# A change to a kernel

A Trainium2 kernel in raw Bass. Each change is traced through the code before it is run; then its result is given, and at the end why.

## The inputs

From the reference program:

~~~python
kernel_name = 'mk_conv_seq_d2_conv_nchw128_9ff37a'
~~~

The reference program's inputs, by name, type and shape:

~~~text
x: float32 [16, 128, 56, 56]
L0_conv_pos_w: float32 [128, 1, 3, 3]
L0_conv_pos_b: float32 [128]
L0_conv_ln1_g: float32 [128]
L0_conv_ln1_b: float32 [128]
L0_conv_qkv_w: float32 [128, 384]
L0_conv_qkv_b: float32 [384]
L0_conv_lepe_w: float32 [128, 1, 5, 5]
L0_conv_lepe_b: float32 [128]
L0_conv_wo_w: float32 [128, 128]
L0_conv_wo_b: float32 [128]
L0_conv_ln2_g: float32 [128]
L0_conv_ln2_b: float32 [128]
L0_conv_mlp_w1: float32 [128, 384]
L0_conv_mlp_b1: float32 [384]
L0_conv_mlp_w2: float32 [384, 128]
L0_conv_mlp_b2: float32 [128]
L1_conv_conv_w: float32 [128, 128, 3, 3]
L1_conv_conv_b: float32 [128]
L1_conv_gn_w: float32 [128]
L1_conv_gn_b: float32 [128]
L1_conv_in_proj_w: float32 [64, 16]
L1_conv_conv1d_w: float32 [32, 1, 4]
L1_conv_conv1d_b: float32 [32]
L1_conv_x_proj_w: float32 [33, 32]
L1_conv_dt_proj_w: float32 [32, 1]
L1_conv_dt_proj_b: float32 [32]
L1_conv_A_log: float32 [32, 16]
L1_conv_D: float32 [32]
L1_conv_out_proj_w: float32 [16, 32]
~~~

## The kernel

This version passes the check below. Parts that the changes do not touch are left out, as marked.

~~~python
from contextlib import ExitStack
import concourse.bass as bass
from concourse import mybir
FP32 = mybir.dt.float32
BF16 = mybir.dt.bfloat16
U32 = mybir.dt.uint32
ALU = mybir.AluOpType
ACT = mybir.ActivationFunctionType
AXX = mybir.AxisListType.X
IMGS, C, H, W = 16, 128, 56, 56
PIX = H * W
NWIN, WS = 7, 8
WPIX = WS * WS
P2 = NWIN * NWIN
STRIP = WS * W
# ... lines 16 to 19 left out
T, K, DI, NS, G = 8, 16, 32, 16, 4
# ... lines 21 to 23 left out
ONE = 1
TOK = T * C
HALF = NS // 2
NB = IMGS // G
EPS_LN, EPS_GN = 1e-6, 1e-5
_V = {}
def _columns():
    at = 0
# ... lines 32 to 38 left out
def layer0(nc, d, x3_dram, ys_dram):
    ctx = ExitStack()
    with ctx:
        def sb(name, shape, dt=FP32):
            return ctx.enter_context(nc.sbuf_tensor(name, shape, dt))
        sems = []
        def sem(name):
            sems.append(ctx.enter_context(nc.semaphore(name)))
            return sems[-1]
        bank = [ctx.enter_context(nc.psum_tensor(f"bank{i}", [C, 512], FP32)) for i in range(8)]
        vec = sb("vec", [C, NV])
        ident = sb("ident", [C, C])
# ... lines 51 to 89 left out
        VSLOTS = 4
# ... lines 91 to 93 left out
        on = sb("on", [C, 2, C])
        hid = sb("hid", [C, 2, MLP, STRIP])
        s_gate = sem("s_gate")
# ... lines 97 to 127 left out
        s_o = sem("s_o")
# ... lines 129 to 152 left out
        LQ = 3
        LROWS = H // (LQ + 1)
        LEPES = LEPE_TAPS * LQ
        LEAD, BODY = 5, 8
# ... lines 157 to 257 left out
        def _(act):
# ... lines 259 to 277 left out
            def window(b, w, par, i=None):
# ... lines 279 to 286 left out
                if i is None or i < NW:
# ... lines 288 to 291 left out
                    for hp in range(2):
                        nc.scalar.activation(prob[:, u, hp], bank[u][:, 256 * hp:256 * hp + 256], ACT.Exp,
                                             bias=nmax[:, u, hp:hp + 1], accum_out=psums[:, u, hp:hp + 1]
                                             ).then_inc(s_p, 1)
            with act.Fori(0, NB) as bq:
                with act.Fori(0, G) as bg:
# ... lines 298 to 310 left out
                    for j in range(2):
                        nc.scalar.activation(qw[:, j], bank[0][:, j * 64:j * 64 + P2], ACT.Identity,
                                             bias=fb[:, j:j + 1], scale=1.0 / WPIX).then_inc(s_qwe, 1)
                    for w in range(LEAD):
                        window(b, w, w % 2, w)
                    def tap_multiply(dy, dx):
# ... lines 317 to 319 left out
                        nc.scalar.activation(product(dx), vpad[:, bass.ds(dy + LQ * LROWS, LROWS), dx:dx + W], ACT.Copy,
                                             scale=vec[:, bass.ds(dy * 5 + dx + _V["lepe_w"][0], 1)]).then_inc(s_lm, 1)
# ... lines 322 to 337 left out
                    for s in range(SN):
                        for j in range(MLP):
# ... lines 340 to 342 left out
                            nc.scalar.activation(hid[:, s % 2, j], bank[3 + j][:, 0:STRIP], ACT.Gelu,
                                                 bias=fb[:, 3 + j:4 + j]).then_inc(s_g, 1)
# ... lines 345 to 349 left out
                    for s in range(SN):
                        act.wait_ge(s_cv, ONE + b * SN + s + 1)
                        p = bank[s % 2]
                        at = s * STRIP
                        lo, up = slice(0, 64), slice(64, 128)
                        n = STRIP if s < SN - 1 else STRIP - WPIX
                        nc.scalar.activation(ysb[lo, at:at + n], p[lo, 0:n], ACT.Identity, bias=v("conv_b", rows=lo))
                        if n < STRIP:
                            nc.scalar.activation(ysb[up, 0:WPIX], p[lo, n:STRIP], ACT.Identity,
                                                 bias=v("conv_b", rows=lo))
                        nc.scalar.activation(ysb[up, WPIX + at:WPIX + at + STRIP], p[up, 0:STRIP], ACT.Identity,
                                             bias=v("conv_b", rows=up)).then_inc(s_ys, 1)
# ... lines 362 to 366 left out
        def _(dve):
# ... lines 368 to 377 left out
            def lepe(b, dy, dx, part):
                src = vpad[:, bass.ds(dy + part * LROWS, LROWS), dx:dx + W]
                dst = oacc[:, part * LROWS:(part + 1) * LROWS, :]
# ... lines 381 to 419 left out
            with dve.Fori(0, NB) as bq:
                with dve.Fori(0, G) as bg:
# ... lines 422 to 486 left out
                    def residual(s):
                        dve.wait_ge(s_wo, ONE + b * SN + s + 1)
                        xs = x1[:, WS * s:WS * (s + 1), :].rearrange("c y x -> c (y x)")
                        nc.vector.scalar_tensor_tensor(out=xs, in0=bank[6 + s % 2][:, 0:STRIP], scalar=v("wo_b"),
                                                       in1=xs, op0=ALU.add, op1=ALU.add).then_inc(s_x2, 1)
# ... lines 492 to 500 left out
                    for s in range(SN):
# ... lines 502 to 504 left out
                        nc.vector.scalar_tensor_tensor(out=xs, in0=bank[6 + s % 2][:, 0:STRIP], scalar=v("mb2"),
                                                       in1=xs, op0=ALU.add, op1=ALU.add).then_inc(s_x3, 1)
        @block.tensor
        def _(pe):
# ... lines 509 to 518 left out
            with pe.Fori(0, NB) as bq:
                with pe.Fori(0, G) as bg:
# ... lines 521 to 572 left out
                    def window(w, par, slot, at, i=None):
# ... lines 574 to 591 left out
                        if i is None or 2 <= i <= NW + 1:
                            u = par
                            pe.wait_ge(s_pte, ONE + n - 1)
                            pe.wait_ge(s_vs[slot], ONE + 16 * TOPK * (b * len(range(slot, NW, VSLOTS)) + at))
                            if i is None or i >= 4:
                                pe.wait_ge(s_on, ONE + n - 3)
                            for hp in range(2):
                                for c in range(2):
                                    m = nc.tensor.matmul(bank[4 + u][:, 64 * hp:64 * hp + 64], pT[:, u, 2 * hp + c],
                                                         vsel[:, slot, c, 64 * hp:64 * hp + 64],
                                                         start=(c == 0), stop=(c == 1))
                            m.then_inc(s_o, 1)
                        if i is None or 1 <= i <= NW:
                            u = (par + 1) % 2
                            pe.wait_ge(s_p, ONE + 2 * n)
                            if i is None or i >= 3:
                                pe.wait_ge(s_pte, ONE + n - 2)
                            for hp in range(2):
                                for c in range(2):
                                    m = nc.tensor.transpose(bank[2 + u][:, C * (2 * hp + c):C * (2 * hp + c + 1)],
                                                            prob[:, u, hp, C * c:C * (c + 1)], ident[:, :])
# ... lines 613 to 615 left out
                    pe.sem_inc(s_gate, 1)
# ... lines 617 to 624 left out
                    def project(s):
                        if s >= 2:
                            pe.wait_ge(s_x2, ONE + b * SN + s - 1)
                        nc.tensor.matmul(bank[6 + s % 2][:, 0:STRIP], wo[:, :], strip_of(oacc, s),
                                         start=True, stop=False)
                        nc.tensor.matmul(bank[6 + s % 2][:, 0:STRIP], wo[:, :],
                                         att[:, NWIN * s:NWIN * (s + 1), :].rearrange("c w (y x) -> c y w x", y=WS),
                                         start=False, stop=True).then_inc(s_wo, 1)
# ... lines 633 to 635 left out
                    project(0)
                    project(1)
                    cen(0, 1)
                    for s in range(SN):
                        if s + 2 < SN:
                            project(s + 2)
# ... lines 642 to 663 left out
                    for s in range(SN):
# ... lines 665 to 667 left out
                        for k, (dy, dx) in enumerate(PTAPS):
# ... lines 669 to 672 left out
def sequences(nc, d, ys_dram, xr_dram):
    ctx = ExitStack()
    with ctx:
        def sb(name, shape, dt=FP32):
            return ctx.enter_context(nc.sbuf_tensor("b_" + name, shape, dt))
        sems = []
        def sem(name):
            sems.append(ctx.enter_context(nc.semaphore("b_" + name)))
            return sems[-1]
        acc = ctx.enter_context(nc.psum_tensor("b_acc", [C, TOK], FP32))
# ... lines 683 to 702 stand in the diff
        xc = sb("xc", [C, 2, T, C])
        zs = sb("zs", [C, 2, T, C])
        pre = sb("pre", [C, TOK])
# ... lines 706 to 712 stand in the diff
        bcs = sb("bcs", [3 * G * HALF, 2, 4, TOK], BF16)
# ... lines 714 to 724 stand in the diff
        s_yc = sem("yc")
        s_yr = sem("yr")
        s_t = sem("t")
        s_te = sem("te")
        s_x = sem("x")
        s_xe = sem("xe")
        s_z = sem("z")
        s_ze = sem("ze")
        s_d = sem("d")
        s_pre = sem("pre")
        s_el = sem("el")
# ... lines 736 to 746 stand in the diff
        s_st = sem("st")
        s_yd = sem("yd")
        s_y = sem("y")
        s_ym = sem("ym")
        s_o = sem("o")
        s_oe = sem("oe")
        s_os = sem("os")
        def v(name, i=0, n=1):
            at = _V[name][0] + i
            return vec[:, at:at + n]
# ... lines 757 to 777 stand in the diff
                for i in range(2):
# ... lines 779 to 788 stand in the diff
                             (wbc, "xp_bc"), (wout, "w_out"), (pickf, "pick")):
                sp.dma_start(dst[:, :], d[src]).then_inc(s_w, 16)
            sp.dma_start(wtap[:, :, :], d["taps"]).then_inc(s_w, 16)
# ... lines 792 to 798 stand in the diff
                                     ).then_inc(s_bcs, 16)
            def store(n):
                sp.wait_ge(s_oe, ONE + n + 1)
                sp.dma_start(xr_dram[bass.ds(n, 1)].rearrange("a c g p -> c (a g) p"), xo[:, :, :]).then_inc(s_os, 16)
            load(0)
            sp.wait_ge(s_yr, ONE + 1)
            load(1)
            split(0, 0)
            def body(n, par):
                if before_end(n, 2):
                    sp.wait_ge(s_yr, ONE + n + 2)
# ... lines 810 to 816 stand in the diff
            chunks(sp, body)
            store(NCH - 1)
            sp.wait_ge(s_os, ONE + 16 * NCH)
        @block.gpsimd
# ... lines 821 to 862 stand in the diff
            act.preload_act_table_set("natural_log_exp_and_others")
# ... lines 864 to 923 stand in the diff
                        act.wait_ge(s_st, ONE + 2 * STEPS * n - 2 * STEPS + STEPS * (h + 1))
                for i in states:
                    nc.scalar.activation(dA[:, h, i, :], dt[:, C:TOK], ACT.Exp,
                                         scale=negA[:, HALF * h + i:HALF * h + i + 1]).then_inc(s_a, 1)
            def evac(n):
                act.wait_ge(s_o, ONE + n + 1)
                act.wait_ge(s_os, ONE + 16 * n)
# ... lines 931 to 970 stand in the diff
            dve.wait_ge(s_w, ONE + 16 * N_W)
            nc.vector.memset(wze[:, :, :], 0.0).then_inc(s_p1, 1)
            dve.wait_ge(s_p1, ONE + 1)
            for i in range(5):
                nc.vector.tensor_tensor(out=wtap[:, i], in0=wtap[:, i], in1=wx[:, :], op=ALU.mult)
            nc.vector.tensor_copy(wze[0:64, 0], wz[0:64, :])
            nc.vector.tensor_copy(wze[64:128, 1], wz[64:128, :])
            nc.vector.tensor_scalar(out=diag_d[:, :], in0=ident[:, :], scalar1=v("D"), scalar2=None, op0=ALU.mult)
            nc.vector.tensor_tensor(out=wdt[:, :], in0=wdt[:, :], in1=dtw[:, :], op=ALU.mult).then_inc(s_p1, 1)
            def front(n):
# ... lines 981 to 1007 stand in the diff
                        dve.wait_ge(s_st, ONE + 2 * STEPS * n + STEPS * h + j)
                    now = hh[:, h, :, C * t:C * (t + 1)]
                    if j % 2 == 0:
                        nc.vector.tensor_tensor(out=tmp[:, :, :], in0=dA[:, h, :, C * (t - 1):C * t],
                                                in1=hh[:, h, :, C * (t - 1):C * t], op=ALU.mult).then_inc(s_st, 1)
                    else:
                        nc.vector.tensor_tensor(out=now, in0=tmp[:, :, :], in1=now, op=ALU.add).then_inc(s_st, 1)
                    for f in between.get(j, ()):
# ... lines 1016 to 1038 stand in the diff
            pe.wait_ge(s_w, ONE + 16 * N_W)
            pe.wait_ge(s_p1, ONE + 2)
            pe.wait_ge(s_p2, ONE + 2)
            def turn(n):
# ... lines 1043 to 1049 stand in the diff
                                            ident[:, :])
                m.then_inc(s_t, 1)
            def pairs(out, w, shift, start, stop):
                m = 4 - shift
                return nc.tensor.matmul(out[:, C * shift:], w, yT[:, 0:m, :].rearrange("c q m -> c (q m)"),
                                        start=start, stop=stop)
            def conv_even(n, k):
                if k == 0:
                    pe.wait_ge(s_te, ONE + n + 1)
                    pe.wait_ge(s_ze, ONE + 2 * n)
                m = pairs(misc[1], wtap[:, 4 - k], k, k == 0, k == 2)
                if k == 2:
                    m.then_inc(s_x, 1)
            def conv_odd(n, k):
                m = pairs(misc[0], wtap[:, 1 - k], k, k == 0, k == 1)
                if k == 1:
                    m.then_inc(s_x, 1)
            def steps(n, par, h):
                pe.wait_ge(s_xe, ONE + 2 * n + 2)
                nc.tensor.matmul(misc[1 - h][:, :], wdt[:, :],
                                 xc[:, par, 4 * h:4 * h + 4, :].rearrange("c t m -> c (t m)"),
                                 start=True, stop=True).then_inc(s_d, 1)
            def bc(n, par, h):
                pe.wait_ge(s_pre, ONE + 2 * n + h + 1)
# ... lines 1074 to 1093 stand in the diff
                    pe.wait_ge(s_ym, ONE + n)
                m = nc.tensor.matmul(acc[:, HT * j:HT * (j + 1)], diag_d[:, :],
                                     xc[:, par, 4 * j:4 * j + 4, :].rearrange("c t m -> c (t m)"),
                                     start=True, stop=False)
                if j == 1:
# ... lines 1099 to 1123 stand in the diff
            for k in range(2):
                conv_odd(0, k)
            for h in range(2):
                steps(0, 0, h)
# ... lines 1128 to 1191 stand in the diff
        def sb(name, shape, dt=FP32):
            return ctx.enter_context(nc.sbuf_tensor("c_" + name, shape, dt))
        sems = []
        def sem(name):
            sems.append(ctx.enter_context(nc.semaphore("c_" + name)))
            return sems[-1]
# ... lines 1198 to 1212 left out
        s_gate = sem("gate")
        s_w = sem("w")
        s_x = [sem("x0"), sem("x1")]
        s_st = sem("st")
# ... lines 1217 to 1233 left out
        def _(sp):
# ... lines 1235 to 1251 left out
        def _(pool):
            for x in sems:
                pool.sem_inc(x, ONE)
            pool.sem_inc(s_res, FREE)
            for x in s_out:
                pool.sem_inc(x, 32)
        @block.tensor
        def _(pe):
            pe.wait_ge(s_w, ONE + 16 * N_W)
            def body(b, q, g, u):
                pe.wait_ge(s_st, ONE + STATS * (b + 1))
# ... lines 1263 to 1265 left out
        def _(act):
# ... lines 1267 to 1272 left out
            def body(b, q, g, u):
                act.preload_act_table_set("natural_log_exp_and_others")
                act.wait_ge(s_m, ONE + 2 * b + 2)
                nc.scalar.activation(rs[:, u], var[:, u], ACT.Ln, bias=eps[:, 0:1], scale=-1.0).then_inc(s_ln, 1)
                act.wait_ge(s_ln, ONE + 2 * b + 1)
                nc.scalar.activation(rs[:, u], rs[:, u], ACT.Exp, scale=-0.5).then_inc(s_ln, 1)
# ... lines 1279 to 1287 left out
        def _(dve):
            dve.wait_ge(s_w, ONE + 16 * N_W)
            nc.vector.memset(eps[:, :], EPS_GN)
            def body(b, q, g, u):
                dve.wait_ge(s_x[u], ONE + 16 * LOADS * (2 * q + g // 2 + 1))
                for j in range(7):
                    nc.vector.bn_stats(out=stats[:, u, j, :], in_=xr[:, u, STRIP * j:STRIP * (j + 1)]
                                       ).then_inc(s_st, 1)
                dve.wait_ge(s_st, ONE + STATS * b + 7)
                dve.sem_inc(s_gate, 1)
                nc.vector.bn_aggr(out=mv[:, u], in_=stats[:, u].rearrange("c j k -> c (j k)")).then_inc(s_st, 1)
                dve.wait_ge(s_st, ONE + STATS * b + 8)
                nc.vector.scalar_tensor_tensor(out=mv[:, u, 1:2], in0=mv[:, u, 0:1], scalar=mv[:, u, 0:1],
                                               in1=mv[:, u, 1:2], op0=ALU.mult, op1=ALU.add).then_inc(s_st, 1)
# ... lines 1302 to 1308 left out
                nc.vector.tensor_tensor(out=sc[:, u], in0=rs[:, u], in1=v("gn_w"), op=ALU.mult).then_inc(s_sc, 1)
# ... lines 1310 to 1327 left out
def kernel(**inputs):
# ... lines 1329 to 1351 left out
    wx, wz = np.zeros((2, G, K, G, DI), f32), np.zeros((2, G, K, G, DI), f32)
# ... lines 1353 to 1357 left out
    pick = np.zeros((3, G, HALF, HALF, G, DI), f32)
    cw = a[L1 + "conv1d_w"][:, 0, :]
    for g in range(G):
# ... lines 1361 to 1369 left out
        for m in range(4):
            at = 1 + NS * (m // 2) + HALF * (m % 2)
# ... lines 1372 to 1397 left out
~~~

## The check

Each version is built for the chip and then run in the instruction-level simulator with its race detector on. The run must end, and the outputs must be finite and agree with the reference within bounds. A version can fail by a data race, a semaphore race, a deadlock, NaN or inf, wrong values, a read of memory that it has not written, or a refusal by the build. The simulator fills memory that was never written with NaN and refuses most reads of bytes that still belong to an earlier tile.

## Change 1, to the kernel above

~~~diff
--- before.py
+++ after.py
@@ -683,20 +683,20 @@
         rep = [ctx.enter_context(nc.psum_tensor(f"b_rep{i}", [C, TOK], FP32)) for i in range(2)]
         misc = [ctx.enter_context(nc.psum_tensor(f"b_misc{i}", [C, 512], FP32)) for i in range(2)]
         NCH = NB * CHUNKS
+        CREPS = 3
         HT = TOK // 2
         vec = sb("vec", [C, NV])
         ident = sb("ident", [C, C])
         diag_d = sb("diag_d", [C, C])
         negA = sb("negA", [C, NS])
-        wx = sb("wx", [C, C])
         wz = sb("wz", [C, C])
         wtap = sb("wtap", [C, 5, C])
         wze = sb("wze", [C, 2, C])
         wdt = sb("wdt", [C, C])
-        dtw = sb("dtw", [C, C])
         wbc = sb("wbc", [C, C])
         wout = sb("wout", [C, G * K])
         pick = sb("pick", [3 * G * HALF, HALF, C], BF16)
+        nident = sb("nident", [C, C], BF16)
         yc = sb("yc", [C, G, CPX])
         yr = sb("yr", [C, T, G, K])
         yT = sb("yT", [C, 4, C])
@@ -706,7 +706,6 @@
         sp_ = sb("sp", [C, TOK])
         dt = pre
         uu = sb("uu", [C, TOK])
-        bcf = sb("bcf", [C, TOK])
         hi = sb("hi", [C, TOK], BF16)
         mid = sb("mid", [C, TOK], BF16)
         lo = sb("lo", [C, TOK], BF16)
@@ -714,11 +713,11 @@
         dA = sb("dA", [C, 2, HALF, TOK - C])
         hh = sb("hh", [C, 2, HALF, TOK])
         tmp = sb("tmp", [C, HALF, C])
-        crep = sb("crep", [C, 2, TOK])
+        wx, dtw = tmp[:, 0], tmp[:, 1]
+        crep = sb("crep", [C, CREPS, TOK])
         ym = sb("ym", [C, TOK])
         pickf = ym[0:3 * G * HALF, :]
         xo = sb("xo", [C, G, CPX])
-        s_gate = sem("gate")
         s_w = sem("w")
         s_p1 = sem("p1")
         s_p2 = sem("p2")
@@ -736,11 +735,14 @@
         s_dt = sem("dt")
         s_u = sem("u")
         s_bc = sem("bc")
-        s_bce = sem("bce")
-        s_sp = sem("spl")
+        s_hi = sem("hi")
+        s_nhi = sem("nhi")
+        s_mid = sem("mid")
+        s_nmid = sem("nmid")
+        s_lo = sem("lo")
         s_bcs = sem("bcs")
         s_rep = sem("rep")
-        s_use = [sem("use0"), sem("use1")]
+        s_use = sem("use")
         s_ce = sem("ce")
         s_pm = sem("pm")
         s_a = sem("a")
@@ -757,21 +759,37 @@
         N_W = 10
         STEPS = 2 * (T - 1)
         block = ctx.enter_context(nc.Block())
-        def early(n):
-            return isinstance(n, int) and n < 2
         POOLED = (1, 3, 5, 6, 7)
-        def base_b(n, h):
-            return 0 if h == 0 and isinstance(n, int) and n == 0 else 32 * n - 8 + 16 * h
-        def base_c(n, h):
-            if h == 1 and isinstance(n, int) and n == NCH - 1:
-                return 32 * NCH - 8
-            return 32 * n + 16 * (1 + h)
-        def half_b(n, h):
-            return 0 if h == 0 and isinstance(n, int) and n == 0 else 16 * n - 4 + 8 * h
-        def half_c(n, h):
-            return 16 * NCH - 4 if h == 1 and isinstance(n, int) and n == NCH - 1 else 16 * n + 8 * (1 + h)
-        def products(n, h, q):
-            return len(POOLED) * (2 * n + h) + q
+        DIRECT = (0, 2, 4)
+        SLOTS = (("p", 0), ("p", 1), ("p", 2), ("b", 0), ("b", 1), ("b", 2), ("b", 3), ("b", 4), ("p", 3), ("b", 5),
+                 ("b", 6), ("b", 7), ("p", 4), ("d", 0), ("d", 1), ("d", 2))
+        AHEAD = 3
+        NP, ND = len(POOLED), len(DIRECT)
+        SUMMED = (1, 3, 0, 5, 2, 6, 4, 7)
+        def is_first(n):
+            return isinstance(n, int) and n == 0
+        def is_last(n):
+            return isinstance(n, int) and n == NCH
+        def before_end(n, left):
+            return not isinstance(n, int) or n + left < NCH
+        def held(n, h):
+            if is_first(n) and h == 0:
+                return [s for s, (kind, _) in enumerate(SLOTS) if kind == "b"]
+            if is_last(n):
+                return [s for s, (kind, _) in enumerate(SLOTS) if kind != "b"]
+            return list(range(len(SLOTS)))
+        def made(n, h, s):
+            before = 0 if is_first(n) and h == 0 else 32 * n + 16 * h - 8
+            return ONE + before + held(n, h).index(s) + 1
+        def taken(n, h, s):
+            before = 0 if is_first(n) and h == 0 else (HALF + ND) * (2 * n + h) - ND
+            return ONE + before + len([x for x in held(n, h) if x <= s and SLOTS[x][0] != "p"])
+        def copied(n, h, q):
+            return ONE + NP * (2 * n + h - 1) + q + 1
+        def pooled(n, h, q):
+            return ONE + NP * (2 * n + h - 1) + q + 1
+        def all_b(n, h):
+            return taken(n, h, SLOTS.index(("b", HALF - 1)))
         def chunks(eng, body):
             body(0, 0)
             with eng.Fori(0, (NCH - 4) // 2) as k:
@@ -779,10 +797,6 @@
                     body(k * 2 + i + 1, (i + 1) % 2)
             for n in range(NCH - 3, NCH):
                 body(n, n % 2)
-        def is_first(n):
-            return isinstance(n, int) and n == 0
-        def before_end(n, left):
-            return not isinstance(n, int) or n + left < NCH
         @block.sync
         def _(sp):
             for dst, src in ((vec, "vecs"), (ident, "ident"), (wx, "wx"), (wz, "wz"), (wdt, "xp_dt"), (dtw, "dt_w"),
@@ -792,7 +806,7 @@
             def load(n):
                 sp.dma_start(yc[:, :, :], ys_dram[bass.ds(n, 1)].rearrange("a c g p -> c (a g) p")).then_inc(s_yc, 16)
             def split(n, par):
-                sp.wait_ge(s_sp, ONE + 4 * n + 4)
+                sp.wait_ge(s_lo, ONE + 2 * n + 2)
                 for part, src in enumerate((hi, mid, lo)):
                     for m in range(4):
                         sp.dma_start(bcs[32 * part:32 * part + 32, par, m, :], src[32 * m:32 * m + 32, :]
@@ -810,7 +824,7 @@
                     load(n + 2)
                 if before_end(n, 1):
                     if not is_first(n):
-                        sp.wait_ge(s_rep, ONE + base_c(n - 1, 1) + HALF)
+                        sp.wait_ge(s_rep, made(n, 0, SLOTS.index(("d", ND - 1))))
                     split(n + 1, 1 - par)
                 if not is_first(n):
                     store(n - 1)
@@ -821,42 +835,21 @@
         def _(pool):
             for x in sems:
                 pool.sem_inc(x, ONE)
-            def reorder(n):
-                pool.wait_ge(s_yc, ONE + 16 * n + 16)
-                pool.wait_ge(s_t, ONE + n)
-                pool.sem_inc(s_gate, 1)
-                nc.gpsimd.tensor_copy(yr[:, :, :, :], yc[:, :, :].rearrange("c g (t k) -> c t g k", k=K)
-                                      ).then_inc(s_yr, 1)
-            def front(n, par):
-                pool.wait_ge(s_sp, ONE + 4 * n + 1)
-                nc.gpsimd.tensor_tensor(out=bcf[:, :], in0=bcf[:, :], in1=hi[:, :], op=ALU.subtract).then_inc(s_sp, 1)
-                pool.wait_ge(s_sp, ONE + 4 * n + 3)
-                nc.gpsimd.tensor_tensor(out=lo[:, :], in0=bcf[:, :], in1=mid[:, :], op=ALU.subtract).then_inc(s_sp, 1)
-                pool.wait_ge(s_dt, ONE + n + 1)
-                if not is_first(n):
-                    for x in s_use:
-                        pool.wait_ge(x, ONE + half_b(n - 1, 1) + HALF // 2)
-                nc.gpsimd.tensor_tensor(out=uu[:, :], in0=dt[:, :], in1=xc[:, par].rearrange("c t m -> c (t m)"),
-                                        op=ALU.mult).then_inc(s_u, 1)
-            def states_out(n, h):
-                pool.wait_ge(s_st, ONE + 2 * STEPS * n + STEPS * (h + 1))
+            def products(n, h):
+                half = 1 - h
+                done = 2 * n + h
+                pool.wait_ge(s_st, ONE + STEPS * done)
                 for q, i in enumerate(POOLED):
-                    pool.wait_ge(s_ce, ONE + products(n, h, q) + 1)
-                    now = hh[:, h, i, :]
-                    nc.gpsimd.tensor_tensor(out=now, in0=crep[:, (h + q) % 2, :], in1=now, op=ALU.mult).then_inc(s_pm, 1)
-            reorder(0)
-            front(0, 0)
-            reorder(1)
+                    pool.wait_ge(s_ce, copied(n, h, q))
+                    now = hh[:, half, i, :]
+                    nc.gpsimd.tensor_tensor(out=now, in0=crep[:, q % CREPS, :], in1=now, op=ALU.mult
+                                            ).then_inc(s_pm, 1)
             def body(n, par):
                 if not is_first(n):
-                    states_out(n - 1, 1)
-                if before_end(n, 1):
-                    front(n + 1, 1 - par)
-                states_out(n, 0)
-                if before_end(n, 2):
-                    reorder(n + 2)
+                    products(n, 0)
+                products(n, 1)
             chunks(pool, body)
-            states_out(NCH - 1, 1)
+            products(NCH, 0)
         @block.scalar
         def _(act):
             act.wait_ge(s_w, ONE + 16 * N_W)
@@ -864,60 +857,63 @@
             nc.scalar.activation(negA[:, :], v("alog", 0, NS), ACT.Exp).then_inc(s_p2, 1)
             act.wait_ge(s_p2, ONE + 1)
             nc.scalar.activation(negA[:, :], negA[:, :], ACT.Copy, scale=-1.0)
+            nc.scalar.activation(nident[:, :], ident[:, :], ACT.Copy, scale=-1.0)
             nc.scalar.activation(pick[:, :, :].rearrange("k n c -> k (n c)"), pickf[:, :], ACT.Copy).then_inc(s_p2, 1)
             act.wait_ge(s_p2, ONE + 2)
+            def reorder(n):
+                act.wait_ge(s_yc, ONE + 16 * n + 16)
+                act.wait_ge(s_t, ONE + n)
+                nc.scalar.activation(yr[:, :, :, :], yc[:, :, :].rearrange("c g (t k) -> c t g k", k=K), ACT.Copy
+                                     ).then_inc(s_yr, 1)
             def turned(n):
                 act.wait_ge(s_t, ONE + n + 1)
                 nc.scalar.activation(yT[:, :, :].rearrange("c q m -> c (q m)"), misc[0][:, :], ACT.Copy).then_inc(s_te, 1)
             def copy_c(n, h, q):
-                i = POOLED[q]
-                act.wait_ge(s_rep, ONE + base_c(n, h) + i + 1)
-                if not (is_first(n) and h == 0 and q < 2):
-                    act.wait_ge(s_pm, ONE + products(n, h, q) - 1)
-                nc.scalar.activation(crep[:, (h + q) % 2, :], rep[i % 2][:, :], ACT.Copy).then_inc(s_ce, 1)
-                act.wait_ge(s_ce, ONE + products(n, h, q) + 1)
-                act.sem_inc(s_use[i % 2], 1)
-            def front(n, par, copy=lambda q: None):
+                slot = SLOTS.index(("p", q))
+                act.wait_ge(s_rep, made(n, h, slot))
+                if q >= CREPS:
+                    act.wait_ge(s_pm, pooled(n, h, q - CREPS))
+                elif not (is_first(n) and h == 1):
+                    act.wait_ge(s_pm, pooled(n, h, q) - NP + (NP - 1 - q) // CREPS * CREPS)
+                nc.scalar.activation(crep[:, q % CREPS, :], rep[slot % 2][:, :], ACT.Copy).then_inc(s_ce, 1)
+            def convolved(n, par):
                 for h in range(2):
                     act.wait_ge(s_x, ONE + 2 * n + h + 1)
-                    if h == 0 and not early(n):
+                    if h == 0 and not (isinstance(n, int) and n < 2):
                         act.wait_ge(s_yd, ONE + n - 1)
                     nc.scalar.activation(xc[:, par, h:T:2, :], misc[1 - h][:, :].rearrange("c (q m) -> c q m", m=C),
                                          ACT.Silu, bias=v("c1b")).then_inc(s_xe, 1)
+            def stepped(n):
                 for h in range(2):
-                    copy(h)
                     act.wait_ge(s_d, ONE + 2 * n + h + 1)
                     if h == 0:
                         act.wait_ge(s_u, ONE + n)
                     nc.scalar.activation(pre[:, HT * h:HT * (h + 1)], misc[1 - h][:, :], ACT.Identity, bias=v("dtb")
                                          ).then_inc(s_pre, 1)
-                for h in range(2):
-                    for q in ((2,), (3, 4))[h]:
-                        copy(q)
-                    act.wait_ge(s_bc, ONE + 2 * n + h + 1)
-                    if h == 0:
-                        act.wait_ge(s_sp, ONE + 4 * n)
-                    nc.scalar.activation(bcf[:, HT * h:HT * (h + 1)], misc[1 - h][:, :], ACT.Copy).then_inc(s_bce, 1)
-                act.wait_ge(s_bce, ONE + 2 * n + 2)
-                act.wait_ge(s_bcs, ONE + 16 * 12 * n)
-                nc.scalar.activation(hi[:, :], bcf[:, :], ACT.Copy).then_inc(s_sp, 1)
-                act.wait_ge(s_pre, ONE + 2 * n + 2)
-                nc.scalar.activation(sp_[:, :], pre[:, :], ACT.Abs).then_inc(s_el, 1)
-                act.preload_act_table_set("natural_log_exp_and_others")
-                act.wait_ge(s_el, ONE + 3 * n + 1)
-                nc.scalar.activation(sp_[:, :], sp_[:, :], ACT.Exp, scale=-1.0).then_inc(s_el, 1)
-                act.wait_ge(s_el, ONE + 3 * n + 2)
-                nc.scalar.activation(sp_[:, :], sp_[:, :], ACT.Ln, bias=1.0).then_inc(s_el, 1)
-                act.wait_ge(s_sp, ONE + 4 * n + 2)
-                nc.scalar.activation(mid[:, :], bcf[:, :], ACT.Copy).then_inc(s_sp, 1)
+            def part(n, h, dst, ready, done):
+                act.wait_ge(ready, ONE + 2 * n + h + 1)
+                if h == 0:
+                    act.wait_ge(s_bcs, ONE + 16 * 12 * n)
+                nc.scalar.activation(dst[:, HT * h:HT * (h + 1)], misc[1 - h][:, :], ACT.Copy).then_inc(done, 1)
+            def softplus(n, k):
+                if k == 0:
+                    act.wait_ge(s_pre, ONE + 2 * n + 2)
+                    act.wait_ge(s_dt, ONE + n)
+                    nc.scalar.activation(sp_[:, :], pre[:, :], ACT.Abs).then_inc(s_el, 1)
+                elif k == 1:
+                    act.wait_ge(s_el, ONE + 3 * n + 1)
+                    nc.scalar.activation(sp_[:, :], sp_[:, :], ACT.Exp, scale=-1.0).then_inc(s_el, 1)
+                else:
+                    act.wait_ge(s_el, ONE + 3 * n + 2)
+                    nc.scalar.activation(sp_[:, :], sp_[:, :], ACT.Ln, bias=1.0).then_inc(s_el, 1)
             def gates(n, par):
                 for h in range(2):
                     act.wait_ge(s_z, ONE + 2 * n + h + 1)
-                    if h == 0 and not early(n):
+                    if h == 0 and not (isinstance(n, int) and n < 2):
                         act.wait_ge(s_ym, ONE + n - 1)
                     nc.scalar.activation(zs[:, par, h:T:2, :], misc[h][:, :].rearrange("c (q m) -> c q m", m=C),
                                          ACT.Silu).then_inc(s_ze, 1)
-            def decay(n, h, states=range(HALF)):
+            def decay(n, h, states):
                 if 0 in states:
                     act.wait_ge(s_dt, ONE + n + 1)
                     if not is_first(n):
@@ -931,40 +927,64 @@
                 nc.scalar.activation(xo[:, :, :].rearrange("c g (t k) -> c t g k", t=T),
                                      misc[1][:, :].rearrange("c (t g k) -> c t g k", t=T, g=G), ACT.Copy
                                      ).then_inc(s_oe, 1)
+            def exp_set():
+                act.preload_act_table_set("natural_log_exp_and_others")
+            reorder(0)
             turned(0)
-            front(0, 0)
-            decay(0, 0)
+            convolved(0, 0)
+            stepped(0)
+            exp_set()
+            for k in range(3):
+                softplus(0, k)
+            for dst, ready, done in ((hi, s_bc, s_hi), (mid, s_nhi, s_mid), (lo, s_nmid, s_lo)):
+                for h in range(2):
+                    part(0, h, dst, ready, done)
+            reorder(1)
+            decay(0, 0, range(HALF))
             gates(0, 0)
             def body(n, par):
                 first, more = is_first(n), before_end(n, 1)
-                act.preload_act_table_set("natural_log_exp_and_others")
+                exp_set()
                 decay(n, 1, range(3))
                 if more:
                     turned(n + 1)
-                decay(n, 1, range(3, HALF))
-                copy = (lambda q: None) if first else (lambda q: copy_c(n - 1, 1, q))
+                if not first:
+                    copy_c(n, 0, 3)
+                decay(n, 1, range(3, 6))
+                if not first:
+                    copy_c(n, 0, 4)
+                decay(n, 1, range(6, HALF))
                 if more:
-                    front(n + 1, 1 - par, copy)
-                else:
-                    for q in range(len(POOLED)):
-                        copy(q)
-                copy_c(n, 0, 0)
-                if more:
-                    decay(n + 1, 0, range(2))
-                copy_c(n, 0, 1)
+                    convolved(n + 1, 1 - par)
+                    stepped(n + 1)
+                    exp_set()
+                    for h in range(2):
+                        part(n + 1, h, hi, s_bc, s_hi)
+                    for k in range(3):
+                        softplus(n + 1, k)
+                    for h in range(2):
+                        part(n + 1, h, mid, s_nhi, s_mid)
+                    for h in range(2):
+                        part(n + 1, h, lo, s_nmid, s_lo)
+                for q in range(AHEAD):
+                    copy_c(n, 1, q)
+                for q in range(AHEAD, NP):
+                    copy_c(n, 1, q)
                 if not first:
                     evac(n - 1)
-                for q in range(2, 4):
-                    if more:
-                        decay(n + 1, 0, range(2 * q - 2, 2 * q))
-                    copy_c(n, 0, q)
-                copy_c(n, 0, 4)
+                if before_end(n, 2):
+                    reorder(n + 2)
                 if more:
-                    decay(n + 1, 0, range(6, 8))
                     gates(n + 1, 1 - par)
+                    exp_set()
+                    decay(n + 1, 0, range(4))
+                for q in range(AHEAD):
+                    copy_c(n + 1, 0, q)
+                if more:
+                    decay(n + 1, 0, range(4, HALF))
             chunks(act, body)
-            for q in range(len(POOLED)):
-                copy_c(NCH - 1, 1, q)
+            for q in range(AHEAD, NP):
+                copy_c(NCH, 0, q)
             evac(NCH - 1)
         @block.vector
         def _(dve):
@@ -981,27 +1001,33 @@
                 dve.wait_ge(s_el, ONE + 3 * n + 3)
                 nc.vector.scalar_tensor_tensor(out=dt[:, :], in0=pre[:, :], scalar=0.0, in1=sp_[:, :], op0=ALU.max,
                                                op1=ALU.add).then_inc(s_dt, 1)
+            def inputs(n, par):
+                dve.wait_ge(s_dt, ONE + n + 1)
+                dve.wait_ge(s_xe, ONE + 2 * n + 2)
+                nc.vector.tensor_tensor(out=uu[:, :], in0=dt[:, :], in1=xc[:, par].rearrange("c t m -> c (t m)"),
+                                        op=ALU.mult).then_inc(s_u, 1)
             def gate(n, par):
                 dve.wait_ge(s_y, ONE + NS * n + NS)
                 dve.wait_ge(s_ze, ONE + 2 * n + 2)
+                if not is_first(n):
+                    dve.wait_ge(s_o, ONE + n)
                 nc.vector.tensor_tensor(out=ym[:, :], in0=acc[:, :], in1=zs[:, par].rearrange("c t m -> c (t m)"),
                                         op=ALU.mult).then_inc(s_ym, 1)
-            ADDED = (0, 2, 1, 4, 3, 5, 6, 7)
             def states_in(n, h, i):
-                dve.wait_ge(s_rep, ONE + base_b(n, h) + i + 1)
+                slot = SLOTS.index(("b", i))
+                dve.wait_ge(s_rep, made(n, h, slot))
                 if not is_first(n):
-                    dve.wait_ge(s_y, ONE + NS * n - NS + HALF * h + ADDED.index(i) + 1)
-                nc.vector.tensor_tensor(out=hh[:, h, i, :], in0=rep[i % 2][:, :], in1=uu[:, :], op=ALU.mult
-                                        ).then_inc(s_use[i % 2], 1)
-            def states_out(n, h, i):
-                dve.wait_ge(s_rep, ONE + base_c(n, h) + i + 1)
-                nc.vector.tensor_tensor(out=hh[:, h, i, :], in0=rep[0][:, :], in1=hh[:, h, i, :], op=ALU.mult
-                                        ).then_inc(s_use[0], 1)
-            BETWEEN = ((0, 1), (2, 4), (4, 8))
+                    dve.wait_ge(s_y, ONE + NS * n - NS + HALF * h + SUMMED.index(i) + 1)
+                nc.vector.tensor_tensor(out=hh[:, h, i, :], in0=rep[slot % 2][:, :], in1=uu[:, :], op=ALU.mult
+                                        ).then_inc(s_use, 1)
+            def states_out(n, h, q):
+                slot = SLOTS.index(("d", q))
+                now = hh[:, 1 - h, DIRECT[q], :]
+                dve.wait_ge(s_rep, made(n, h, slot))
+                nc.vector.tensor_tensor(out=now, in0=rep[slot % 2][:, :], in1=now, op=ALU.mult).then_inc(s_use, 1)
             def recur(n, h, between):
                 dve.wait_ge(s_a, ONE + NS * n + HALF * (h + 1))
-                for x in s_use:
-                    dve.wait_ge(x, ONE + half_b(n, h) + HALF // 2)
+                dve.wait_ge(s_use, all_b(n, h))
                 for j in range(STEPS):
                     t = j // 2 + 1
                     if j > 0:
@@ -1016,23 +1042,29 @@
                         f()
                 dve.wait_ge(s_st, ONE + 2 * STEPS * n + STEPS * (h + 1))
             front(0)
+            inputs(0, 0)
             def body(n, par):
                 dve.wait_ge(s_u, ONE + n + 1)
                 for i in range(HALF):
                     states_in(n, 0, i)
-                recur(n, 0, {} if is_first(n) else
-                      {j: [lambda i=i: states_out(n - 1, 1, i)] for i, j in BETWEEN})
+                if not is_first(n):
+                    states_out(n, 0, 0)
+                    states_out(n, 0, 1)
+                recur(n, 0, {} if is_first(n) else {0: [lambda: states_out(n, 0, 2)]})
                 for i in range(HALF):
                     states_in(n, 1, i)
-                between = {j: [lambda i=i: states_out(n, 0, i)] for i, j in BETWEEN}
                 if not is_first(n):
-                    between[0] = [lambda: gate(n - 1, 1 - par)]
+                    gate(n - 1, 1 - par)
+                states_out(n, 1, 0)
+                states_out(n, 1, 1)
+                between = {0: [lambda: states_out(n, 1, 2)]}
                 if before_end(n, 1):
                     between[2] = [lambda: front(n + 1)]
+                    between[4] = [lambda: inputs(n + 1, 1 - par)]
                 recur(n, 1, between)
             chunks(dve, body)
-            for i, j in BETWEEN:
-                states_out(NCH - 1, 1, i)
+            for q in range(ND):
+                states_out(NCH, 0, q)
             gate(NCH - 1, (NCH - 1) % 2)
         @block.tensor
         def _(pe):
@@ -1043,7 +1075,6 @@
                 pe.wait_ge(s_yr, ONE + n + 1)
                 if not is_first(n):
                     pe.wait_ge(s_ze, ONE + 2 * n - 1)
-                pe.sem_inc(s_gate, 1)
                 for q in range(4):
                     m = nc.tensor.transpose(misc[0][:, C * q:C * (q + 1)],
                                             yr[:, 2 * q:2 * q + 2].rearrange("c b g k -> c (b g k)"),
@@ -1074,20 +1105,44 @@
                 nc.tensor.matmul(misc[1 - h][:, :], wbc[:, :],
                                  xc[:, par, 4 * h:4 * h + 4, :].rearrange("c t m -> c (t m)"),
                                  start=True, stop=True).then_inc(s_bc, 1)
+            def less(n, h, src, taken_, done):
+                pe.wait_ge(taken_, ONE + 2 * n + h + 1)
+                nc.tensor.matmul(misc[1 - h][:, :], nident[:, :], src[:, HT * h:HT * (h + 1)], start=False, stop=True,
+                                 skip_group_check=True).then_inc(done, 1)
             def gates(n, h, projected):
                 if h == 1 and projected:
                     pe.wait_ge(s_oe, ONE + n - 1)
                 else:
-                    pe.wait_ge(s_bce, ONE + 2 * n + 2)
+                    pe.wait_ge(s_lo, ONE + 2 * n + 2)
                 pairs(misc[h], wze[:, h], 0, True, True).then_inc(s_z, 1)
-            def repeat(n, par, c, h, i):
-                if not c and h == 0 and i == 0:
-                    pe.wait_ge(s_bcs, ONE + 192 * n + 192)
-                if not (is_first(n) and c == 0 and h == 0 and i < 2):
-                    pe.wait_ge(s_use[i % 2], ONE + (half_c if c else half_b)(n, h) + i // 2)
+            def repeat(n, par, h, s):
+                if s not in held(n, h):
+                    return
+                kind, q = SLOTS[s]
+                here = held(n, h)
+                if kind == "b":
+                    i, of, block_ = q, par, h
+                    if h == 0 and q == 0:
+                        pe.wait_ge(s_bcs, ONE + 192 * n + 192)
+                else:
+                    i = (POOLED if kind == "p" else DIRECT)[q]
+                    of, block_ = (par if h == 1 else 1 - par), 2 + (1 - h)
+                prior = [x for x in here if x < s and x % 2 == s % 2]
+                if prior:
+                    at, was = (n, h), prior[-1]
+                elif is_first(n) and h == 0:
+                    at = None
+                else:
+                    at = (n, 0) if h == 1 else (n - 1, 1)
+                    was = [x for x in held(*at) if x % 2 == s % 2][-1]
+                if at is not None:
+                    if SLOTS[was][0] == "p":
+                        pe.wait_ge(s_ce, copied(*at, SLOTS[was][1]))
+                    else:
+                        pe.wait_ge(s_use, taken(*at, was))
                 for j in range(2):
-                    m = nc.tensor.matmul(rep[i % 2][:, HT * j:HT * (j + 1)], pick[:, i],
-                                         bcs[:, par, 2 * c + h, HT * j:HT * (j + 1)], start=True, stop=True)
+                    m = nc.tensor.matmul(rep[s % 2][:, HT * j:HT * (j + 1)], pick[:, i],
+                                         bcs[:, of, block_, HT * j:HT * (j + 1)], start=True, stop=True)
                 m.then_inc(s_rep, 1)
             def skip(n, par, j):
                 if j == 0:
@@ -1099,25 +1154,21 @@
                     m.then_inc(s_yd, 1)
             def add(n, h, i):
                 if i in POOLED:
-                    pe.wait_ge(s_pm, ONE + products(n, h, POOLED.index(i)) + 1)
+                    pe.wait_ge(s_pm, pooled(n, h, POOLED.index(i)))
                 else:
-                    pe.wait_ge(s_use[0], ONE + half_c(n, h) + i // 2 + 1)
+                    pe.wait_ge(s_use, taken(n, h, SLOTS.index(("d", DIRECT.index(i)))))
                 for j in range(2):
-                    m = nc.tensor.matmul(acc[:, HT * j:HT * (j + 1)], ident[:, :], hh[:, h, i, HT * j:HT * (j + 1)],
-                                         start=False, stop=(h == 1 and i == HALF - 1))
+                    m = nc.tensor.matmul(acc[:, HT * j:HT * (j + 1)], ident[:, :],
+                                         hh[:, 1 - h, i, HT * j:HT * (j + 1)],
+                                         start=False, stop=(h == 0 and i == SUMMED[-1]))
                 m.then_inc(s_y, 1)
-            AFTER_C = ((), (), (0,), (), (2, 1), (), (4, 3), ())
-            AFTER_B = {1: 5, 3: 6, 5: 7}
-            def late(n, h, i):
-                if i in AFTER_B:
-                    add(n, h, AFTER_B[i])
-            def project(n, tokens):
+            def project(n):
                 pe.wait_ge(s_ym, ONE + n + 1)
-                for t in tokens:
+                pe.wait_ge(s_lo, ONE + 2 * min(n + 3, NCH) if isinstance(n, int) else ONE + 2 * n + 6)
+                for t in range(T):
                     m = nc.tensor.matmul(misc[1][:, G * K * t:G * K * (t + 1)], ym[:, C * t:C * (t + 1)], wout[:, :],
                                          start=True, stop=True)
-                    if t == T - 1:
-                        m.then_inc(s_o, 1)
+                m.then_inc(s_o, 1)
             turn(0)
             for k in range(3):
                 conv_even(0, k)
@@ -1128,64 +1179,73 @@
             for h in range(2):
                 bc(0, 0, h)
             for h in range(2):
+                less(0, h, hi, s_hi, s_nhi)
+            for h in range(2):
+                less(0, h, mid, s_mid, s_nmid)
+            for h in range(2):
                 gates(0, h, False)
             def body(n, par):
                 first, more = is_first(n), before_end(n, 1)
                 other = 1 - par
-                for i in range(HALF):
-                    repeat(n, par, 0, 0, i)
+                def after(i):
                     if not first:
-                        late(n - 1, 0, i)
-                    if more:
-                        if i == 6:
-                            turn(n + 1)
-                        if i == 7:
-                            conv_even(n + 1, 0)
-                for i in range(HALF):
-                    if not first:
-                        repeat(n - 1, other, 1, 1, i)
-                    if more:
-                        for k in range(2) if i < 2 else ():
-                            if i == 0:
-                                conv_even(n + 1, 1 + k)
-                            else:
-                                conv_odd(n + 1, k)
-                        if 2 <= i < 4:
-                            steps(n + 1, other, i - 2)
-                        if i in (5, 7):
-                            bc(n + 1, other, i // 2 - 2)
-                    if not first:
-                        for k in AFTER_C[i]:
-                            add(n - 1, 1, k)
-                for i in range(HALF):
-                    repeat(n, par, 0, 1, i)
-                    if not first:
-                        late(n - 1, 1, i)
-                for i in range(HALF):
-                    repeat(n, par, 1, 0, i)
-                    if i < 2:
-                        skip(n, par, i)
-                    for k in AFTER_C[i]:
-                        add(n, 0, k)
-                    if i == 3 and not first:
-                        pe.wait_ge(s_bce if more else s_ze, ONE + 2 * n + (3 if more else 2))
-                        project(n - 1, range(T))
-                    if more and i == 5:
-                        gates(n + 1, 0, False)
-                    if more and i == 7:
-                        gates(n + 1, 1, not first)
+                        add(n, 0, SUMMED[i])
+                for s in range(AHEAD, len(SLOTS)):
+                    repeat(n, par, 0, s)
+                    if more and s == 4:
+                        turn(n + 1)
+                    if more and s in (9, 10, 11):
+                        conv_even(n + 1, s - 9)
+                    if more and s in (12, 13):
+                        conv_odd(n + 1, s - 12)
+                after(0)
+                after(1)
+                if more:
+                    for h in range(2):
+                        steps(n + 1, other, h)
+                after(2)
+                after(3)
+                if more:
+                    for h in range(2):
+                        bc(n + 1, other, h)
+                after(4)
+                if more:
+                    for h in range(2):
+                        less(n + 1, h, hi, s_hi, s_nhi)
+                after(5)
+                after(6)
+                if more:
+                    for h in range(2):
+                        less(n + 1, h, mid, s_mid, s_nmid)
+                for s in range(AHEAD):
+                    repeat(n, par, 1, s)
+                after(7)
+                for s in range(AHEAD, len(SLOTS)):
+                    repeat(n, par, 1, s)
+                for j in range(2):
+                    skip(n, par, j)
+                add(n, 1, SUMMED[0])
+                add(n, 1, SUMMED[1])
+                if not first:
+                    project(n - 1)
+                add(n, 1, SUMMED[2])
+                if more:
+                    gates(n + 1, 0, False)
+                add(n, 1, SUMMED[3])
+                if more:
+                    gates(n + 1, 1, not first)
+                for i in SUMMED[4:7]:
+                    add(n, 1, i)
+                for s in range(AHEAD):
+                    repeat(n + 1, other, 0, s)
+                add(n, 1, SUMMED[7])
             chunks(pe, body)
-            last = NCH - 1
-            for i in AFTER_B:
-                late(last, 0, i)
-            for i in range(HALF):
-                repeat(last, last % 2, 1, 1, i)
-                for k in AFTER_C[i]:
-                    add(last, 1, k)
-            for i in AFTER_B:
-                late(last, 1, i)
-            pe.wait_ge(s_oe, ONE + last)
-            project(last, range(T))
+            for s in range(AHEAD, len(SLOTS)):
+                repeat(NCH, NCH % 2, 0, s)
+            for i in SUMMED:
+                add(NCH, 0, i)
+            pe.wait_ge(s_oe, ONE + NCH - 1)
+            project(NCH - 1)
 def normalise(nc, d, x3_dram, xr_dram, out):
     ctx = ExitStack()
     with ctx:
~~~

### Trace

1. Hunks, in order.
- Buffers: `wx`, `dtw` become `tmp[:, 0]`, `tmp[:, 1]`; `bcf` goes; bf16 `nident` arrives; `crep` grows to 3 slots.
- Semaphores: `gate`, `bce`, `spl`, `use0/1` go; `hi`, `nhi`, `mid`, `nmid`, `lo`, `use` arrive.
- Counters `held`, `made`, `taken`, `copied`, `pooled` over 16 `SLOTS`.
- SP: `split` waits on `s_lo`, and on `made(n, 0, 15)`.
- Pool keeps only `products`.
- ACT gains `reorder`, `part`, `softplus`; new body order.
- DVE gains `inputs`, an `s_o` wait in `gate`, slot-indexed `rep`.
- PE gains `less`; `repeat`, `add`, `project` and the body are rewritten.

2. Space. SBUF per partition: −512 −512 −4096 +256 +4096 = −768 bytes. PSUM is unchanged at 2 + 4 + 2 = 8 banks.

3. Can `recur` overwrite `tmp` while `wx`/`dtw` are needed? The DMAs write them under `s_w`; the DVE setup reads them and ends in `s_p1` = 2. PE waits on `s_p1, ONE + 2`, and `recur` waits on `s_a`, which descends from PE results. `nident` is written before the `pick` copy that raises `s_p2` to 2, which PE also awaits; the Trainium skill, "PSUM — Partial Sum Buffer", states that ScalarE's queue is strict FIFO.

4. The split in PSUM. `bc` writes `misc[1 - h]` with `start=True`, setting the written-bits. `part` waits on `s_bc` 2n+h+1 and reads it into bf16 `hi`. `less` waits on `s_hi` 2n+h+1 and adds −hi with `start=False`. The same page says such a matmul adds where bits are set, and no `start=True` reaches that bank in between. `mid` follows `s_nhi`, `lo` follows `s_nmid`, so hi + mid + lo is what it was. Both matmul operands are bf16 in SBUF; ACT reads PSUM and writes SBUF. What `skip_group_check` does inside the builder is not printed. `part(n, 0)` waits on `s_bcs` 192n before overwriting what `split(n − 1)` reads, and `split(n)` waits on `s_lo` 2n+2, so two splits are never in flight on `s_bcs`.

5. Do the counters agree with issue order? `s_rep`: group (0,0) holds 8 slots; (0,1) starts at 16−8 = 8; (1,0) at 32−8 = 24 = 8+16; (NCH,0) at 32·NCH−8. `s_use`: (0,0) gives 8, (0,1) starts at 11−3 = 8, (NCH,0) at 22·NCH−3 = 8+11(2·NCH−1). DVE issues b0..b7, d0, d1, d2, the order `taken` counts, and is the only incrementer. `s_ce`, `s_pm`: (0,1) gives 1..5, (1,0) 6..10; ACT issues (n,1) q0..4, (n+1,0) q0..2, then q3, q4 in the next body. All four agree.

6. Reuse of `rep` and `crep`. `repeat` waits for the consumer of the previous slot of equal parity: in (0,0) slot 5 after 3, slot 9 after 7; slot 0 of (0,1) after slot 10; in the last group slot 8 after 2, slot 13 after 1. For `crep`, q=0 waits for the previous group's q=3, q=1 for q=4, q=2 for q=2 (`2 // 3 * 3` = 0), and q=3, 4 for this group's q=0, 1. Each is the last reader of slot `q % 3`.

7. Indices. Group (n,1) takes `bcs[:, par, 2]` onto `hh[:, 0]`; pool waits on `s_st` 14(2n+1), the end of `recur(n, 0)`. Group (n,0) takes `bcs[:, 1 - par, 3]` onto `hh[:, 1]` after 14·2n. `repeat(n + 1, other, 0, s)` gives `of = par`, chunk n's copy. SP overwrites `bcs[:, 1 - par]` only after slot 15 of (n,0), its last reader.

8. `acc` and `s_y`. Order: `skip(n)`, eight `add(n, 1)` (16n+1..16n+8), eight `add(n + 1, 0)` ending with `stop`. `states_in(n, h, i)` waits on 16(n−1)+8h+`SUMMED.index(i)`+1, the add that reads that `hh` row. `gate(n)` waits on 16n+16 and `s_o` n; `skip(n)` waits on `s_ym` n.

9. The `misc` banks. `turn(n + 1)` waits on `s_ze` 2n+1, `conv_even` on 2n+2. `project(n - 1)` waits on `s_lo` 2n+4, the end of chunk n+1's reads; `gates(n + 1, 1)` waits on `s_oe` n. In the last body the old `s_ze` wait is gone: can `project(NCH - 2)` write `misc[1]` under ACT's `gates(NCH - 1)`? Slot 3 of (NCH−1,0) waits on `copied(…, 1)`, which ACT issues after `gates` on its FIFO queue, so the read is covered. `min` caps `s_lo` at 2·NCH, which is reached.

10. Waits lost with removed blocks. Pool's `s_use` wait before `uu`: `inputs(n + 1)` now sits inside `recur(n, 1)`, after `all_b(n, 1)`. `xc[:, other]` read by `inputs(n - 1)`: `stepped(n)` waited on `s_u` n earlier on ACT. `pre` aliasing `dt`: `stepped(n + 1)` waits on `s_d`, via `steps` and `s_xe` from `convolved`, issued after `decay(n, 1)`. `sp_` gains `s_dt` n. `reorder` keeps its `s_yc` and `s_t` waits. No printed line waits on `s_gate`; the Trainium skill does not say what such a bare increment serves.

11. Is there a cycle? Group (n,0): slots 3, 4 need copies q1, q2 from ACT's previous body, behind `decay(n, 0)`, which needs `front(n)` at j=2 of `recur(n - 1, 1)`, whose d slots PE made earlier. Slot 10 needs copy q3, behind `turned(n + 1)`; `turn` is issued at s=4 and `reorder(n + 1)` ran a body earlier. Group (n,1): slot 2 needs `copy_c(n, 1, 0)`, behind the `lo` parts, whose `less` calls precede it on PE. Slot 15 needs d0, behind `gate(n - 1)`, which needs `after(7)` and `project(n - 2)`, both issued earlier. `evac(n - 1)` needs `project(n - 1)`, whose own waits are only for `gate(n - 1)` and `s_lo`; `s_os` 16(n−1) comes from SP's previous body. The tail (NCH,0) has copies q3, q4, three `states_out` and five products, all issued. Every wait is met by something earlier.

12. Weighing. No printed line gives a race, a miscount, an unwritten read or a cycle. The riskiest new access is `less` accumulating into a `misc` bank that ACT reads between matmuls; `pe.wait_ge(taken_, ONE + 2 * n + h + 1)` and `act.wait_ge(ready, ONE + 2 * n + h + 1)` close it in both directions. Residual doubt lies in the builder's handling of `skip_group_check` and the removed `s_gate`. The version is expected to pass.

Verdict before the run: it passes the check (chance of passing: 66 in 100).

### Result

The version failed with a semaphore race.

~~~text
SemaphoreRace: Activation (I-4535) waits for semaphore $166 b_d >= 2, which can be met by Pool (I-4270) (incremented it to 1), PE (I-6419) (incremented it to 2) and also by PE (I-6419) (incremented it to 2), PE (I-6421) (incremented it to 3): on hardware the wait may pass after either.
~~~

## Trying a fix

The wait is `act.wait_ge(s_d, ONE + 2 * n + h + 1)` at n = h = 0: at least 2. Pool's opening `pool.sem_inc(x, ONE)` plus PE's first `steps` increment meets it, but so do PE's two increments alone, if Pool's is late. Previously Pool's `reorder(0)` raised `s_yr` after the whole loop, and PE waited on it. The change moved `reorder` to ACT. Now `conv_even` waiting on `s_ze` orders only Pool increments up to `ze`; `d` comes next in `sems`, and later names share the gap. One wait must put the chain after the entire loop. ACT before `reorder(0)` is the root: PE's `s_t`, SP's `load(1)` and DVE's `front(0)` all follow from it. `s_os` is created last.

~~~diff
--- before.py
+++ after.py
@@ -930,4 +930,5 @@
             def exp_set():
                 act.preload_act_table_set("natural_log_exp_and_others")
+            act.wait_ge(s_os, ONE)
             reorder(0)
             turned(0)
~~~

Pool raises `s_os` last, so passing this wait implies every starting increment, and `s_yr` hands that order to PE and SP. The first `store` follows ACT's own `evac(0)`, so its increments come after the new wait and cannot race with it. No count or buffer changes, and Pool's loop waits for nothing, so no cycle arises. The remaining risk is a second fault that the early stop hid, such as an error in the rewritten slot counters or in `less`. Chance of passing: 84 in 100.

The patched version passed the check.

The pass confirms that one wait on ACT closes the race, and that the early stop hid no second fault this check can see. It does not show what a chip does, as the patched version was not run on one. The patch cures the fault by real ordering. ACT's first `reorder` and all that follows it now start after Pool's loop; ACT's set-up before it may still overlap the loop. The try's "later names share the gap" is too wide: ACT waits on `s_u`, which Pool raises after `pre`, before it first raises `s_pre`, so that semaphore was already covered; `s_bc`, which comes after `s_u` in `sems`, was not.

## Why change 1 failed

For a wait for at least a count, an increment that the wait did not count is safe when it is ordered after the wait, or after the increments that the wait counted. Here the wait counts Pool's starting increment and PE's first `steps`. PE's second `steps` follows the first but is ordered neither after Pool's increment nor after the wait, so the two PE increments alone can meet it. Before the change Pool's own `s_yr` increment, issued after its start-up loop, protected these lines. For this wait only the checker objects: both sets contain PE's first `steps`, and the Trainium skill, "PSUM — Partial Sum Buffer", states that matmuls complete in program order, so a late Pool increment only delays ACT.

The trace in hindsight. No step visited `for x in sems: pool.sem_inc(x, ONE)`, printed as context directly above the removed `reorder`. Step 10 said "`reorder` keeps its `s_yc` and `s_t` waits". It listed the block's waits but not what its `s_yr` increment had guaranteed to PE. Comparing PE's waits before `steps(0, 0, 0)` with the declaration order would have shown coverage ending at `s_ze`, one short of `s_d`.

Step 1's "Pool keeps only `products`" is false, since Pool keeps its start-up loop. Step 5's "is the only incrementer" of `s_use` is false, since that loop increments it too. Step 11's "Every wait is met by something earlier" shows that waits can be met, not that only one set meets them. The counts of steps 2, 5, 6 and 9 recount correctly. Step 12's "No printed line gives a race" is false: the start-up loop, `steps`, the `s_d` wait in `stepped` and the declarations are all printed. Step 12's doubts, `skip_group_check` and the removed `s_gate`, both stand in the patched version, which passed.

To carry over. When work moves off the engine that pre-increments all semaphores at start-up, check what still orders that whole loop before the first increments of the other engines, by comparing their early waits with the loop's order.
